# A change to a kernel

A Trainium2 kernel in raw Bass. Each change is traced through the code before it is run; then its result is given, and at the end why.

## The inputs

From the reference program:

~~~python
kernel_name = 'mk_macaron_d1_jaxref_r8_a5b7fc'
~~~

The reference program's inputs, by name, type and shape:

~~~text
L0_attn_x: float32 [1, 1024, 256]
L0_attn_Wq: float32 [256, 256]
L0_attn_Wk: float32 [256, 256]
L0_attn_Wv: float32 [256, 256]
L0_attn_Wo: float32 [256, 256]
L0_attn_norm_w: float32 [256]
L0_ffn_gate_w: float32 [16, 256]
L0_ffn_sgate_w: float32 [1, 256]
L0_ffn_w13: float32 [16, 352, 256]
L0_ffn_w2: float32 [16, 256, 176]
L0_ffn_shared_gate_up_w: float32 [1408, 256]
L0_ffn_shared_down_w: float32 [256, 704]
~~~

## The kernel

This version passes the check below. Parts that the changes do not touch are left out, as marked.

~~~python
import math
from contextlib import ExitStack
import numpy as np
import concourse.bass as bass
from concourse import mybir
F32 = mybir.dt.float32
F32R = mybir.dt.float32r
I32 = mybir.dt.int32
ALU = mybir.AluOpType
ACT = mybir.ActivationFunctionType
AX = mybir.AxisListType
P = 128
N = 1024
D = 256
KD = D // P
NT = N // P
HALF = 512
# ... lines 18 to 35 stand in the diff
NX, NY = 6, 4
ZR = 4
ZEROS = (NA - 1) * (NT + 1) + 1
# ... lines 39 to 48 stand in the diff
    a = a.unsqueeze(axis)
    shape = list(a.shape)
    shape[axis] = n
    return a.broadcast_to(shape)
def macaron(nc, x, w13, w2a, w2b, wsh1, wsh2, wgate, wkqv, woT, normw, consts, iconsts, out):
    ctx = ExitStack()
    def sb(name, shape, dt=F32):
        return ctx.enter_context(nc.sbuf_tensor(name, shape, dt))
    def sem(name):
        return ctx.enter_context(nc.semaphore(name))
    with ctx:
        ps = ctx.enter_context(nc.psum_tensor("ps", [P, 8, HALF], F32))
        slots_dram = nc.dram_tensor("slots", [SLOTS, ROW], F32, kind="Internal").ap()
        sums_dram = [[nc.dram_tensor(f"sums{f}_{a}", [N + P, D], F32, kind="Internal").ap() for a in range(NA)]
                     for f in range(2)]
        cst = sb("cst", [P, C_ALL])
        ics = sb("ics", [P, I_ALL], I32)
        X = sb("X", [P, NT, D])
        XR = sb("XR", [P, NT, ROW])
        XT = sb("XT", [P, KD, N])
        WH = sb("WH", [P, NE, KD, 2 * FE], F32R)
# ... lines 70 to 92 left out
        WS2 = sb("WS2", [P, NJ, D])
        WG = sb("WG", [P, KD, NC])
        WA = aside(KD, 3 * D)
        WO = aside(NH, D)
        nw = sb("nw", [P, NH])
# ... lines 98 to 103 stand in the diff
        st6 = sb("st6", [P, NT, 6])
        mv = sb("mv", [P, NT, 2])
        lnv = sb("lnv", [P, NT])
        rstd = sb("rstd", [P, NT])
        lg = sb("lg", [P, NT, NE])
        ex = sb("ex", [P, NT, NE])
        pr = sb("pr", [P, NT, NE])
        m8 = sb("m8", [P, NT, 8])
        t1 = sb("t1", [P, NT])
        t2 = sb("t2", [P, NT])
# ... lines 114 to 120 stand in the diff
        low = sb("low", [P, NE])
        high = sb("high", [P, NE])
        pos = sb("pos", [P, NT, TOPK], I32)
        cmp = sb("cmp", [P, TL, NE])
        v1 = sb("v1", [P, TL])
# ... lines 126 to 131 stand in the diff
                with nc.sbuf_tensor("ht", [P, 2, D], F32R) as ht_all:
                    with nc.sbuf_tensor("hl", [P, 2, D], F32R) as hl_all:
# ... lines 134 to 136 left out
        AR_HM = 4 * HALF + 2 * FE
        AR_YS = AR_HM + 2 * HM
        ar = sb("ar", [P, AR_YS + ZR * ROW])
        def area(at, n):
            return ar[:, at:at + n]
# ... lines 142 to 148 stand in the diff
        blank = area(AR_YS, ZR * ROW)
        back = aside(8 * (NA - 1), D)
        acb = [back[:, 4 * i:4 * i + 4, :].rearrange("p (a t) n -> p a t n", a=NA - 1) for i in range(NT // 2)]
        A = area(0, 2 * N).rearrange("p (h n) -> p h n", h=NH)
# ... lines 153 to 155 left out
        V = back[:, 0:NT, :]
# ... lines 157 to 160 left out
        U = [area(AR_YS + i * NH * P, NH * P).rearrange("p (h n) -> p h n", h=NH) for i in range(2)]
        ST = [aside(NH, P) for _ in range(3)]
        lf, ls, lm, G = (area(4 * HALF + i * NH * NT, NH * NT).rearrange("p (h t) -> p h t", h=NH) for i in range(4))
        SM = [aside(NH * P) for _ in range(3)]
        OT = [aside(NH, P) for _ in range(4)]
        Os = [cmp[:, p * 16:(p + 1) * 16, :].rearrange("p t e -> p (t e)").rearrange("p (h n) -> p h n", h=NH) for p in range(2)]
        rl = sb("rl", [P, NT])
        rr = sb("rr", [P, NT])
# ... lines 169 to 176 stand in the diff
        dump_no = ics[:, I_DUMP:I_DUMP + TL]
        s_x = [sem(f"s_x{q}") for q in range(4)]
        s_cst, s_ics, s_wg, s_ws, s_ws2, s_w2, s_wa, s_wo, s_fill, s_zero, s_zero2, s_init, s_out = (
            sem(n) for n in "s_cst s_ics s_wg s_ws s_ws2 s_w2 s_wa s_wo s_fill s_zero s_zero2 s_init s_out".split())
        s_we = [sem(f"s_we{q}") for q in range(NE // 4)]
        s_wh, s_wl, s_xl = (sem(n) for n in "s_wh s_wl s_xl".split())
# ... lines 183 to 190 stand in the diff
            sem(n) for n in "s_tx s_xtc s_l1 s_sil s_hma s_hm s_ht s_htc s_hl s_l2 s_y".split())
        s_sum = [sem(f"s_sum{a}") for a in range(NA)]
        s_acb = [sem(f"s_acb{i}") for i in range(NT // 2)]
        s_back, s_xa, s_xb, s_xu = sem("s_back"), sem("s_xa"), sem("s_xb"), sem("s_xu")
        a_kp, a_qp, a_sk, a_s2, a_sq, a_q, a_wo = (sem("a_" + n) for n in "kp qp sk s2 sq q wo".split())
        a_steps, a_L, a_K, a_A, a_e = (sem("a_" + n) for n in "steps L K A e".split())
# ... lines 197 to 202 left out
                eng.wait_ge(s, v)
        def half(h):
# ... lines 205 to 214 stand in the diff
        def ups(f, u):
            return (NJ - 1) * (2 * f + u // NJ) + min(u % NJ + 1, NJ - 1)
# ... lines 217 to 222 left out
        def _(sp):
# ... lines 224 to 227 left out
            sp.dma_start(cst[:, :], consts).then_inc(s_cst, 16)
            sp.dma_start(WG[:, :, :], wgate).then_inc(s_wg, 16)
            load_x(2)
            load_x(3)
            sp.dma_start(ics[:, :], iconsts).then_inc(s_ics, 16)
# ... lines 233 to 242 stand in the diff
                sp.dma_start(WR[:, e:e + 4, :, :], w13[e:e + 4].rearrange("e k p n -> p e k n")).then_inc(s_we[e // 4], 16)
            sp.wait_ge(s_w2z, 2)
# ... lines 245 to 250 stand in the diff
                sp.dma_start(rows, spread(blank[:, 0:3 * D], 1, (NT + 1) // 3)).then_inc(s_zero, 16)
            def meanwhile(i):
                if i < ZEROS:
                    a, t = divmod(i + NT, NT + 1)
                    sp.dma_start(sums_dram[1][a][tok(t), :], zeros[:, 0:D]).then_inc(s_zero2, 16)
            for f in range(2):
                if f == 1:
                    sp.wait_ge(s_xu, NT)
# ... lines 259 to 273 stand in the diff
                    sp.wait_ge(s_sum[a], 16 * turns_of(a) * (f + 1))
                for q in range(NT // 2):
                    for a in range(LATE):
                        rows = sums_dram[f][a][0:N, :].rearrange("(p t) n -> p t n", p=P)[:, 2 * q:2 * q + 2, :]
                        sp.dma_start(acb[q][:, a, :, :], rows).then_inc(s_acb[q], 16)
# ... lines 279 to 290 left out
        def _(pe):
            def keep_warm(n, bank):
                for _ in range(n):
                    pe.matmul(ps[:, bank, :], warm[:, 0:P], warm[:, :], start=True, stop=True)
            def turned(c, t):
                pe.wait_ge(s_xn, NT * c + t + 1)
                wait(pe, s_xc, NT * c + t - (1 if c < 2 else 0))
                for k in range(KD):
                    mm = pe.transpose(ps[:, t_bank(c, t), k * P:(k + 1) * P], XR[:, t, k * P:(k + 1) * P], ident)
                mm.then_inc(s_tp, 1)
# ... lines 301 to 314 stand in the diff
                    pe.wait_ge(s_ws, 32)
                if u == 2:
                    pe.wait_ge(s_ws2, 32)
                wait(pe, s_uh, UNITS * f + u - 1)
                last = j == NJ - 1
                for k in range(KD):
                    mm = pe.matmul(ps[:, 4 + u % 2, :], WS1[:, k, 2 * j, :], XT[:, k, half(h)],
                                   start=k == 0, stop=k == KD - 1)
                mm.then_inc(s_ug, 1)
                if not last:
                    for k in range(KD):
                        mm = pe.matmul(ps[:, 6 + u % 2, :], WS1[:, k, 2 * j + 1, :], XT[:, k, half(h)],
                                       start=k == 0, stop=k == KD - 1)
                    mm.then_inc(s_uu, 1)
            def unit_out(f, u):
                h, j = u // NJ, u % NJ
# ... lines 331 to 340 stand in the diff
                    mm = pe.matmul(ps[:, 2 * h + i // 2, i % 2 * D:(i % 2 + 1) * D], Hs[u % 2][rows, tok(i)], WS2[rows, j, :],
                                   start=first and i % 2 == 0, stop=done, skip_group_check=True)
                mm.then_inc(s_u2, 1)
            def slot_turn(f, i):
                pe.wait_ge(s_xs[i % NX], 16 * (len(range(i % NX, TL, NX)) * f + i // NX + 1))
# ... lines 346 to 349 left out
                for k in range(KD):
                    mm = pe.transpose(ps[:, i % 2, k * P:(k + 1) * P], xs[i % NX][:, k * P:(k + 1) * P], ident)
                mm.then_inc(s_tx, 1)
            def slot_in(f, i, e):
                if i == 0:
# ... lines 355 to 361 stand in the diff
                for k in range(KD):
                    token = xt[i % 2][:, k * P:(k + 1) * P]
                    pe.matmul(to, token, WH[:, bass.ds(e, 1), k, :].rearrange("p a n -> p (a n)"), start=k == 0, stop=False)
                    pe.matmul(to, token, WL[:, bass.ds(e, 1), k, :].rearrange("p a n -> p (a n)"), start=False, stop=False)
                pe.wait_ge(s_xl, TL * f + i + 1)
                for k in range(KD):
                    mm = pe.matmul(to, xl[i % 2][:, k * P:(k + 1) * P], WH[:, bass.ds(e, 1), k, :].rearrange("p a n -> p (a n)"),
# ... lines 369 to 376 left out
            def slot_out(f, i, e):
# ... lines 378 to 395 left out
                pe.matmul(to, lo[:, P:2 * P], W2B[:, bass.ds(e, 1), :].rearrange("p a n -> p (a n)"), start=False, stop=True).then_inc(s_l2, 1)
            def expert(i):
                return nc.values_load(tab[0:1, i:i + 1], engines=[mybir.EngineType.PE], min_val=0, max_val=NE - 1,
                                      skip_runtime_bounds_check_because="a count of tiles, held at the last expert's number")
            def ffn(f):
# ... lines 401 to 419 stand in the diff
                e[0] = expert(0)
                slot_turn(f, 0)
                keep_warm(8, 6)
                for i in range(TL + 2):
                    if i < TL:
                        slot_in(f, i, e[i])
                    if i + 1 < TL:
                        e[i + 1] = expert(i + 1)
                        slot_turn(f, i + 1)
                    if 1 <= i <= TL:
# ... lines 430 to 437 stand in the diff
            def attention():
                def project(h, e, cols, bank, done):
                    for k in range(KD):
                        mm = pe.matmul(ps[:, bank + 2 * h + e, :], WA[:, k, cols + e * P:cols + (e + 1) * P], XT[:, k, half(h)],
# ... lines 442 to 504 left out
                def product(t):
# ... lines 506 to 512 left out
                    for k in range(NH):
# ... lines 514 to 519 stand in the diff
                        kv(i - 1)
# ... lines 521 to 530 left out
                    if 5 <= i < NT + 5:
                        turned(2, i - 5)
# ... lines 533 to 539 stand in the diff
            attention()
            ffn(1)
        @block.scalar
        def _(act):
            chain = [0]
            def rates(c, t, n):
                some = slice(t, t + n)
# ... lines 547 to 550 left out
            def copied(c, t):
                act.wait_ge(s_tp, NT * c + t + 1)
                src = ps[:, t_bank(c, t), 0:D].rearrange("p (k n) -> p k n", k=KD)
                act.activation(XT[:, :, tok(t)], src, ACT.Copy).then_inc(s_xc, 1)
            def norm(c):
                rates(c, 0, 2)
# ... lines 557 to 572 stand in the diff
                rows = slice(0, LAST if u % NJ == NJ - 1 else P)
                act.activation(Sg[u % 2][rows, :], ps[rows, 4 + u % 2, :], ACT.Silu).then_inc(s_usi, 1)
            def slots(f):
                def turned(i):
                    act.wait_ge(s_tx, TL * f + i + 1)
                    wait(act, s_l1, TL * f + i - 1)
                    act.activation(xt[i % 2], ps[:, i % 2, 0:D], ACT.Copy).then_inc(s_xtc, 1)
# ... lines 580 to 606 left out
            def part2(u):
                some = PARTED2.get(u, (0, 0))
                for e in range(*some):
                    if e == 0:
                        act.wait_ge(s_w2q, 32)
                    wait(act, s_w2d, e - 1)
# ... lines 613 to 619 stand in the diff
            def part(u):
                for e in range(*PARTED.get(u, (0, 0))):
                    if e % 4 == 0:
                        act.wait_ge(s_we[e // 4], 16)
                    act.activation(WH[:, e, :, :], WR[:, e, :, :], ACT.Copy).then_inc(s_wh, 1)
# ... lines 625 to 638 stand in the diff
                for h in range(2):
                    for e in range(NH):
                        act.wait_ge(a_kp, 2 * h + e + 1)
                        act.activation(A[:, e, half(h)], ps[:, 2 * h + e, :], ACT.Sigmoid).then_inc(a_sk, 1)
# ... lines 643 to 701 left out
                step(2)
# ... lines 703 to 708 stand in the diff
            act.preload_act_table_set("natural_log_exp_and_others")
            attention()
            ffn(1)
        @block.gpsimd
# ... lines 713 to 721 stand in the diff
                            in_=XR[:, t, :], in_offset=None).then_inc(s_disp, 16)
                    if f == 1 and t in (2, 5):
                        pool.wait_ge(s_disp, 16 * TOPK * (NT * f + t + 1))
            def gather_sums(f):
                pool.wait_ge((s_zero, s_zero2)[f], 16 * (NA, ZEROS)[f])
                pool.wait_ge(s_init, 16 * (f + 1))
                for i in range(TL):
                    a = TABLE[i]
                    pool.wait_ge(s_y, TL * f + i + 1)
                    wait(pool, s_sum[a], 16 * (turns_of(a) * f + turns_of(a, i)))
# ... lines 732 to 737 stand in the diff
                    pool.memset(SM[a][:, :], 0.0).then_inc(a_steps, 1)
# ... lines 739 to 776 left out
        def _(dve):
            chain = [0]
            def link(ins):
                chain[0] += 1
                ins.then_inc(s_chain, 1)
                dve.wait_ge(s_chain, chain[0])
            def experts(a):
                return spread(a, 2, NE)
            def stats(c, t):
# ... lines 786 to 793 left out
                link(dve.bn_stats(st6[:, t, :], X[:, t, :]))
                dve.bn_aggr(mv[:, t, :], st6[:, t, :]).then_inc(s_mv, 1)
            def scale(c, t):
# ... lines 797 to 811 stand in the diff
                    dve.wait_ge(s_uu, ups(f, u))
                wait(dve, s_u2, UNITS * f + u - 1)
                if u % NJ < NJ - 1:
                    ins = dve.tensor_tensor(Hs[u % 2], ps[:, 6 + u % 2, :], Sg[u % 2], ALU.mult)
                else:
                    ins = dve.tensor_tensor(Hs[u % 2][0:LAST, :], ps[LAST:P, 4 + u % 2, :], Sg[u % 2][0:LAST, :], ALU.mult)
                ins.then_inc(s_uh, 1)
            def part(f, u):
                for e in range(*PARTED.get(u, (0, 0))):
                    if f == 0:
                        dve.wait_ge(s_wh, e + 1)
                    elif e % 4 == 0:
                        dve.wait_ge(s_we[e // 4], 32)
                    dve.tensor_tensor(WL[:, e, :, :], WR[:, e, :, :], WH[:, e, :, :].bitcast(F32), ALU.subtract).then_inc(s_wl, 1)
            def part2(f, u):
                if f == 0:
                    for e in range(*PARTED2.get(u, (0, 0))):
# ... lines 829 to 835 stand in the diff
                        elif e == 0:
                            dve.wait_ge(s_w2, 32)
                        some = slice(e, e + W2_STEP)
                        dve.tensor_tensor(W2L[:, some, :], W2R[:, some, :], W2H[:, some, :].bitcast(F32), ALU.subtract).then_inc(s_w2l, 1)
            def shared_sum(t):
                dve.scalar_tensor_tensor(X[:, t, :], ps[:, t // 2, t % 2 * D:(t % 2 + 1) * D], gate[:, t:t + 1],
                                         X[:, t, :], ALU.mult, ALU.add).then_inc(s_xsh, 1)
            def shared_sums(f, h, units):
# ... lines 844 to 895 stand in the diff
                    link(dve.tensor_reduce(to, cmp[:, :, :], AX.X, ALU.add))
                if f > 0:
# ... lines 898 to 903 stand in the diff
                dve.tensor_tensor(valid[:, :], v1[:, :], v2[:, :], ALU.subtract).then_inc(s_tab, 1)
            def slots(f):
                def expert(i):
                    return nc.values_load(tab[0:1, i:i + 1], engines=[mybir.EngineType.DVE], min_val=0, max_val=NE - 1,
                                          skip_runtime_bounds_check_because="a count of tiles, held at the last expert's number")
                def hidden(i, e):
                    dve.wait_ge(s_xs[i % NX], 16 * (len(range(i % NX, TL, NX)) * f + i // NX + 1))
                    row = xs[i % NX]
# ... lines 912 to 919 left out
                def turned(i):
                    dve.wait_ge(s_htc, TL * f + i + 1)
                    wait(dve, s_l2, TL * f + i - 1)
                    dve.tensor_tensor(hl[i % 2], ps[:, 6 + i % 2, 0:2 * P], ht[i % 2].bitcast(F32), ALU.subtract).then_inc(s_hl, 1)
# ... lines 924 to 943 left out
            def combine(f, t):
                done = s_xa if f == 0 else s_xb
                if f == 1:
                    dve.wait_ge(s_back, 32)
                    dve.wait_ge(s_acb[t // 2], 32 * LATE)
                    for a in range(LATE):
                        wait(dve, s_xb, LATE * t + a if a > 0 else 0)
                        dve.tensor_tensor(X[:, t, :], X[:, t, :], acb[t // 2][:, a, t % 2, :], ALU.add).then_inc(s_xb, 1)
                if t >= NT // 2:
                    dve.wait_ge(s_u2, UNITS * (f + 1))
# ... lines 954 to 976 stand in the diff
                numbers()
                for h in range(2):
                    dve.wait_ge(a_s2, 2 * h + 2)
                    dve.tensor_scalar(K[:, :, half(h)], E1[:, :, half(h)], -1.0, 1.0, ALU.mult, ALU.add).then_inc(a_K, 1)
# ... lines 981 to 1028 left out
                for i in range(NT + 4):
# ... lines 1030 to 1037 left out
                        values(i + 2)
                    if 3 <= i < NT + 3:
# ... lines 1040 to 1045 stand in the diff
            dve.memset(ones[:, :], 1.0)
            dve.memset(eps_ln[:, :], LN_EPS)
# ... lines 1048 to 1062 stand in the diff
    def tiles(w):
        return np.ascontiguousarray(w.reshape(-1, P, w.shape[1]).transpose(1, 0, 2))
# ... lines 1065 to 1069 left out
    s, t = np.arange(P)[:, None], np.arange(P)[None, :]
    tri = (s <= t).astype(np.float32)
    c = np.zeros((P, C_ALL), np.float32)
    c[:, C_ID:C_ID + P] = np.eye(P)
# ... lines 1074 to 1081 stand in the diff
    ic[:, I_TOK:I_TOK + NT] = s * NT + np.arange(NT)
    ic[:, I_DUMP:I_DUMP + TL] = N + s
    return {
        "x": tiles(a["L0_attn_x"][0]),
# ... lines 1086 to 1107 left out
~~~

## The check

Each version is built for the chip and then run in the instruction-level simulator with its race detector on. The run must end, and the outputs must be finite and agree with the reference within bounds. A version can fail by a data race, a semaphore race, a deadlock, NaN or inf, wrong values, a read of memory that it has not written, or a refusal by the build. The simulator fills memory that was never written with NaN and refuses most reads of bytes that still belong to an earlier tile.

## Change 1, to the kernel above

~~~diff
--- before.py
+++ after.py
@@ -18,18 +18,19 @@
 NE, TOPK = 16, 4
 FE, FS = 176, 704
 KE = FE // 2
-PARTED = {3: (0, 3), 4: (3, 6), 5: (6, 9), 6: (9, 13), 7: (13, NE)}
+PARTED = {2: (0, 4), 3: (4, 8), 4: (8, 12), 5: (12, NE)}
 FA, RB = P, P // 2
 FB = FE - FA
 W2_STEP = 4
-PARTED2 = {8: (0, 8), 9: (8, NE)}
+PARTED2 = {6: (0, 8), 7: (8, NE)}
 HM = FA + 2 * RB
 NC = NE + 1
 CH = 64
 NH = 2
 LN_EPS, RMS_EPS = 1e-5, 1e-6
 TL = (TOPK * N + NE * (P - 1)) // P
-SLOTS = TL * P
+CAP = N + P
+SLOTS = NE * CAP + P
 R_CF, R_ID, ROW = D, D + NE, D + NE + 4
 NA = 3
 TABLE = [i % NA for i in range(TL)]
@@ -39,10 +40,14 @@
 NJ = 6
 LAST = FS - (NJ - 1) * P
 UNITS = 2 * NJ
-FRONT = UNITS - 1
+FRONT = (9, 8)
+HT = NT // 2
 SHARED = NT + NT // 2
-C_ID, C_TRI, C_LE, C_SE, C_ST, C_SLOT, C_TILE = 0, 128, 384, 512, 640, 768, 768 + TL
-C_ALL = C_TILE + TL
+C_ID, C_TRI, C_LE, C_SE, C_ST, C_SLOT = 0, 128, 384, 512, 512 + HT * NE, 512 + 2 * HT * NE
+C_TILE = C_SLOT + TL
+C_BASE = C_TILE + TL
+C_ALL = C_BASE + NE
+RK = 256
 I_TOK, I_DUMP = 0, NT
 I_ALL = NT + TL
 def spread(a, axis, n):
@@ -98,6 +103,7 @@
         eps_ln = sb("eps_ln", [P, 1])
         eps_rms = sb("eps_rms", [P, 1])
         one = sb("one", [P, 1])
+        mark = sb("mark", [P, 1])
         ones = sb("ones", [P, P])
         zeros = sb("zeros", [P, ROW])
         warm = sb("warm", [P, HALF], mybir.dt.bfloat16)
@@ -114,7 +120,7 @@
         sgt = sb("sgt", [P, NT])
         gate = sb("gate", [P, NT])
         gt = sb("gt", [P, NT, NE])
-        upto = sb("upto", [P, NE, NT])
+        upto = [sb(f"upto{h}", [P, NE, HT]) for h in range(2)]
         ti = sb("ti", [P, NE], I32)
         tf = sb("tf", [P, NE])
         cum = sb("cum", [P, NE])
@@ -126,6 +132,8 @@
         v2 = sb("v2", [P, TL])
         valid = sb("valid", [P, TL], I32)
         tab = sb("tab", [P, TL], I32)
+        first_row = sb("first_row", [P, TL], I32)
+        last_row = sb("last_row", [P, NE], I32)
         idx = sb("idx", [P, TL], I32)
         with nc.sbuf_tensor("xt", [P, 2, D], F32R) as xt_all:
             with nc.sbuf_tensor("xl", [P, 2, D], F32R) as xl_all:
@@ -142,7 +150,7 @@
         Sg = [area(h * HALF, HALF) for h in range(2)]
         Hs = [area((2 + h) * HALF, HALF) for h in range(2)]
         sg = [area(4 * HALF + h * FE, FE) for h in range(2)]
-        eq, ce = (area(4 * HALF + 2 * FE - (2 - i) * NT * NE, NT * NE).rearrange("p (t e) -> p t e", e=NE) for i in range(2))
+        eq, ce, by_e = (area(4 * HALF + 2 * FE - (3 - i) * HT * NE, HT * NE).rearrange("p (t e) -> p t e", e=NE) for i in range(3))
         hm = [area(AR_HM + h * HM, HM) for h in range(2)]
         xs = [XR[:, i, :] for i in range(NX)]
         ys = [area(AR_YS + i * D, D) for i in range(NY)]
@@ -169,8 +177,9 @@
         ident = cst[:, C_ID:C_ID + P]
         tri2 = cst[:, C_TRI:C_TRI + NH * P].bitcast(I32)
         minus_later = cst[:, C_LE:C_LE + P]
-        scan_e = cst[:, C_SE:C_SE + P]
-        scan_t = cst[:, C_ST:C_ST + P]
+        scan_e = cst[:, C_SE:C_SE + HT * NE]
+        scan_t = cst[:, C_ST:C_ST + HT * NE]
+        base1 = cst[:, C_BASE:C_BASE + NE]
         slot_no = cst[:, C_SLOT:C_SLOT + TL]
         tile_no = cst[:, C_TILE:C_TILE + TL]
         token_no = ics[:, I_TOK:I_TOK + NT]
@@ -183,8 +192,9 @@
         s_w2z, s_w2q, s_w2h, s_w2l, s_w2b, s_w2t, s_w2d = (sem(n) for n in "s_w2z s_w2q s_w2h s_w2l s_w2b s_w2t s_w2d".split())
         s_set, s_ids = sem("s_set"), sem("s_ids")
         s_mv, s_ln, s_rs, s_xn, s_tp, s_xc = (sem(n) for n in "s_mv s_ln s_rs s_xn s_tp s_xc".split())
-        s_lg, s_lgc, s_ex, s_sgx, s_sel, s_rank, s_pos, s_disp, s_tab, s_chain = (
-            sem(n) for n in "s_lg s_lgc s_ex s_sgx s_sel s_rank s_pos s_disp s_tab s_chain".split())
+        s_lg, s_lgc, s_ex, s_sgx, s_sel, s_rank, s_pos, s_disp, s_last, s_tab, s_chain = (
+            sem(n) for n in "s_lg s_lgc s_ex s_sgx s_sel s_rank s_pos s_disp s_last s_tab s_chain".split())
+        s_added = sem("s_added")
         s_ug, s_uu, s_usi, s_uh, s_u2, s_xsh = (sem(n) for n in "s_ug s_uu s_usi s_uh s_u2 s_xsh".split())
         s_xs = [sem(f"s_xs{i}") for i in range(NX)]
         s_tx, s_xtc, s_l1, s_sil, s_hma, s_hm, s_ht, s_htc, s_hl, s_l2, s_y = (
@@ -205,10 +215,16 @@
             return slice(h * HALF, (h + 1) * HALF)
         def tok(t):
             return slice(t * P, (t + 1) * P)
+        def tiles_of(h):
+            return slice(HT * h, HT * (h + 1))
         def quarter(q):
             return slice(q * D, (q + 1) * D)
         def t_bank(c, t):
             return (t % 2, 6 + t % 2, 3)[c]
+        def logits_bank(f, h):
+            return 5 if f == 1 and h == 1 else 2
+        def ranks_bank(f, h):
+            return 4 if f == 1 and h == 0 else 3
         B_KT, B_SC, B_KV, B_Y = 4, 5, 6, 7
         def rates_to(c, t):
             return NT // 2 * c + (t // 2 + 1 if c < 2 else t + 1)
@@ -233,10 +249,7 @@
             sp.dma_start(WS1[:, :, 0:4, :], wsh1[:, :, 0:4, :]).then_inc(s_ws, 16)
             sp.dma_start(WS2[:, 0:2, :], wsh2[:, 0:2, :]).then_inc(s_ws, 16)
             sp.wait_ge(s_set, 1)
-            fill = slots_dram.rearrange("(p t) n -> p (t n)", p=P)
-            most = TL // ZR * ZR * ROW
-            sp.dma_start(fill[:, 0:most].rearrange("p (t n) -> p t n", n=ZR * ROW), spread(blank, 1, TL // ZR)).then_inc(s_fill, 16)
-            sp.dma_start(fill[:, most:], blank[:, 0:TL % ZR * ROW]).then_inc(s_fill, 16)
+            sp.dma_start(slots_dram[NE * CAP:, :], zeros[:, :]).then_inc(s_fill, 16)
             sp.dma_start(WS1[:, :, 4:, :], wsh1[:, :, 4:, :]).then_inc(s_ws2, 16)
             sp.dma_start(WS2[:, 2:, :], wsh2[:, 2:, :]).then_inc(s_ws2, 16)
             for e in range(0, NE, 4):
@@ -245,6 +258,14 @@
             for at in (0, RB):
                 sp.dma_start(W2Q[at:at + FB, :, :], w2b).then_inc(s_w2q, 16)
             sp.dma_start(W2R[:, :, :], w2a).then_inc(s_w2, 16)
+            def row(of, i):
+                return nc.values_load(of[0:1, i:i + 1], engines=[mybir.EngineType.SP], min_val=0, max_val=NE * CAP,
+                                      skip_runtime_bounds_check_because="a row of an expert's, held at the last ones")
+            def tails(f):
+                sp.wait_ge(s_last, f + 1)
+                for e in range(NE):
+                    sp.dma_start(slots_dram[bass.ds(row(last_row, e), P), :], zeros[:, :]).then_inc(s_fill, 16)
+            tails(0)
             sp.dma_start(sums_dram[0][0][N:N + P, :], zeros[:, 0:D]).then_inc(s_zero, 16)
             for a in range(1, NA):
                 rows = sums_dram[0][a][:, :].rearrange("(p t) n -> p (t n)", p=P).rearrange("p (t n) -> p t n", n=3 * D)
@@ -259,15 +280,19 @@
                     for e in range(0, NE, 4):
                         sp.dma_start(WR[:, e:e + 4, :, :], w13[e:e + 4].rearrange("e k p n -> p e k n")).then_inc(s_we[e // 4], 16)
                     sp.dma_start(W2R[:, :, :], w2a).then_inc(s_w2, 16)
+                    tails(1)
+                sp.wait_ge(s_tab, f + 1)
+                sp.wait_ge(s_fill, 16 * (1 + NE * (f + 1)))
                 sp.wait_ge(s_disp, 16 * NT * TOPK * (f + 1))
                 for i in range(TL):
                     wait(sp, s_hm, TL * f + i - NX + 1)
-                    sp.dma_start(xs[i % NX], slots_dram[tok(i), :]).then_inc(s_xs[i % NX], 16)
+                    sp.dma_start(xs[i % NX], slots_dram[bass.ds(row(first_row, i), P), :]).then_inc(s_xs[i % NX], 16)
                     if i == NX - 1:
                         sp.wait_ge(s_xsh, SHARED * f + NT)
                         sp.dma_start(sums_dram[f][0][0:N, :].rearrange("(p t) n -> p t n", p=P), X[:, :, :]).then_inc(s_init, 16)
                     if f == 0 and i >= NX:
                         meanwhile(i - NX)
+                sp.wait_ge(s_added, f + 1)
                 sp.wait_ge(s_sum[LATE], 16 * turns_of(LATE) * (f + 1))
                 sp.dma_start(X[:, :, :], sums_dram[f][LATE][0:N, :].rearrange("(p t) n -> p t n", p=P)).then_inc(s_back, 16)
                 for a in range(LATE):
@@ -301,14 +326,20 @@
             def logits(f, t):
                 pe.wait_ge(s_xc, NT * 2 * f + t + 1)
                 for k in range(KD):
-                    mm = pe.matmul(ps[:, 2, t * NC:(t + 1) * NC], XT[:, k, tok(t)], WG[:, k, :], start=k == 0, stop=k == KD - 1)
-                if t == NT - 1:
+                    mm = pe.matmul(ps[:, logits_bank(f, t // HT), t * NC:(t + 1) * NC], XT[:, k, tok(t)], WG[:, k, :], start=k == 0, stop=k == KD - 1)
+                if t % HT == HT - 1:
                     mm.then_inc(s_lg, 1)
-            def ranks(f):
-                pe.wait_ge(s_sel, f + 1)
-                pe.matmul(ps[:, 3, 0:NT * NE], ones[:, :], upto[:, :, :].rearrange("p e t -> p t e"), start=True, stop=False)
-                pe.matmul(ps[:, 3, 0:NT * NE], minus_later, gt[:, :, :].rearrange("p t e -> p (t e)"), start=False, stop=True)
-                pe.matmul(ps[:, 3, NT * NE:NT * NE + NE], ones[:, :], upto[:, :, NT - 1], start=True, stop=True).then_inc(s_rank, 1)
+            def ranks(f, h):
+                pe.wait_ge(s_sel, 2 * f + h + 1)
+                if h == 1:
+                    count = ps[:, 3, RK + NT * NE:RK + NT * NE + NE]
+                    pe.matmul(count, ones[:, :], upto[0][:, :, HT - 1], start=True, stop=False)
+                    pe.matmul(count, ones[:, :], upto[1][:, :, HT - 1], start=False, stop=True)
+                to = ps[:, ranks_bank(f, h), RK + h * HT * NE:RK + (h + 1) * HT * NE]
+                pe.matmul(to, ones[:, :], upto[h][:, :, :].rearrange("p e t -> p t e"), start=True, stop=False)
+                if h == 1:
+                    pe.matmul(to, ones[:, :], spread(upto[0][:, :, HT - 1], 1, HT), start=False, stop=False)
+                pe.matmul(to, minus_later, gt[:, tiles_of(h), :].rearrange("p t e -> p (t e)"), start=False, stop=True).then_inc(s_rank, 1)
             def unit_in(f, u):
                 h, j = u // NJ, u % NJ
                 if u == 0:
@@ -331,10 +362,10 @@
                 if u == 0:
                     pe.wait_ge(s_xc, NT * (2 * f + 1))
                 if u == NJ:
-                    pe.wait_ge(s_pos, f + 1)
-                if u == FRONT:
+                    pe.wait_ge(s_tab, f + 1)
+                if u == FRONT[f]:
                     pe.wait_ge(s_y, TL * (f + 1))
-                first, done = j == 0 or u == FRONT, j == NJ - 1 or u == FRONT - 1
+                first, done = j == 0 or u == FRONT[f], j == NJ - 1 or u == FRONT[f] - 1
                 pe.wait_ge(s_uh, UNITS * f + u + 1)
                 rows = slice(0, LAST if j == NJ - 1 else P)
                 for i in range(4):
@@ -355,7 +386,7 @@
                     pe.wait_ge(s_wl, NE * (f + 1))
                 pe.wait_ge(s_xtc, TL * f + i + 1)
                 if i < 2:
-                    pe.wait_ge(s_uh, UNITS * f + FRONT)
+                    pe.wait_ge(s_uh, UNITS * f + FRONT[f])
                 else:
                     pe.wait_ge(s_hm, TL * f + i - 1)
                 to = ps[:, 4 + i % 2, 0:2 * FE]
@@ -401,19 +432,35 @@
                 if f == 0:
                     pe.wait_ge(s_cst, 16)
                     pe.wait_ge(s_wg, 16)
-                    for t in range(NT + 1):
-                        if t < NT:
+                    for t in range(HT + 1):
+                        if t < HT:
                             turned(0, t)
                         if t > 0:
                             logits(0, t - 1)
-                unit_in(f, 0)
-                ranks(f)
-                unit_in(f, 1)
-                unit_out(f, 0)
-                for u in range(2, FRONT):
+                    unit_in(0, 0)
+                    ranks(0, 0)
+                    unit_in(0, 1)
+                    for t in range(HT, NT + 1):
+                        if t < NT:
+                            turned(0, t)
+                        if t > HT:
+                            logits(0, t - 1)
+                    unit_out(0, 0)
+                    unit_in(0, 2)
+                    ranks(0, 1)
+                else:
+                    pe.wait_ge(s_pos, 3)
+                    unit_in(1, 0)
+                    ranks(1, 1)
+                    pe.wait_ge(s_sgx, 4)
+                    unit_in(1, 1)
+                    unit_out(1, 0)
+                    unit_in(1, 2)
+                unit_out(f, 1)
+                for u in range(3, FRONT[f]):
                     unit_in(f, u)
                     unit_out(f, u - 1)
-                unit_out(f, FRONT - 1)
+                unit_out(f, FRONT[f] - 1)
                 keep_warm((6, 18)[f], 6)
                 pe.wait_ge(s_tab, f + 1)
                 e = [None] * TL
@@ -430,8 +477,8 @@
                         slot_hidden(f, i - 1)
                     if i >= 2:
                         slot_out(f, i - 2, e[i - 2])
-                unit_in(f, FRONT)
-                for u in range(FRONT + 1, UNITS):
+                unit_in(f, FRONT[f])
+                for u in range(FRONT[f] + 1, UNITS):
                     unit_in(f, u)
                     unit_out(f, u - 1)
                 unit_out(f, UNITS - 1)
@@ -514,6 +561,8 @@
                         mm = pe.matmul(ps[:, B_Y, D:D + 1], Os[t % 2][:, k, :], ones[:, 0:1], start=k == 0, stop=k == NH - 1)
                     mm.then_inc(f_y, 1)
                 for i in range(NT + 6):
+                    if i == NT + 3:
+                        ranks(1, 0)
                     if i < NT:
                         turn_k(i)
                     if 1 <= i < NT:
@@ -533,7 +582,7 @@
                     if i >= 6:
                         logits(1, i - 6)
                     if i >= NT + 1:
-                        keep_warm(3, B_SC)
+                        keep_warm(3, B_KV)
             pe.wait_ge(s_set, 1)
             keep_warm(6, 3)
             ffn(0)
@@ -557,16 +606,18 @@
                 for q in range(1, 4):
                     copied(c, 2 * q - 2)
                     copied(c, 2 * q - 1)
+                    if c == 0 and 2 * q == HT:
+                        router(0, 0)
                     rates(c, 2 * q, 2)
                 if c > 0:
                     act.preload_act_table(ACT.Sigmoid)
                 for t in range(NT - 2, NT):
                     copied(c, t)
-            def router(f):
-                act.wait_ge(s_lgc, f + 1)
-                act.activation(ex[:, :, :], lg[:, :, :], ACT.Exp).then_inc(s_ex, 1)
-                sgate = ps[:, 2, 0:NT * NC].rearrange("p (t c) -> p t c", c=NC)[:, :, NE]
-                act.activation(sgt[:, :], sgate, ACT.Exp, scale=-1.0).then_inc(s_sgx, 1)
+            def router(f, h):
+                act.wait_ge(s_lgc, 2 * f + h + 1)
+                act.activation(ex[:, tiles_of(h), :], lg[:, tiles_of(h), :], ACT.Exp).then_inc(s_ex, 1)
+                sgate = ps[:, logits_bank(f, h), 0:NT * NC].rearrange("p (t c) -> p t c", c=NC)[:, tiles_of(h), NE]
+                act.activation(sgt[:, tiles_of(h)], sgate, ACT.Exp, scale=-1.0).then_inc(s_sgx, 1)
             def unit(f, u):
                 act.wait_ge(s_ug, UNITS * f + u + 1)
                 wait(act, s_uh, UNITS * f + u - 1)
@@ -613,7 +664,7 @@
                     act.activation(w2t[e % 2][RB:P, :], W2Q[RB:P, e, :], ACT.Copy).then_inc(s_w2t, 1)
                 for e in range(*some, W2_STEP):
                     act.activation(W2B[0:RB, e:e + W2_STEP, :], W2Q[0:RB, e:e + W2_STEP, :], ACT.Copy).then_inc(s_w2b, 1)
-                if u == FRONT - 1:
+                if u == FRONT[0] - 1:
                     act.wait_ge(s_w2, 16)
                     for e in range(0, NE, W2_STEP):
                         act.activation(W2H[:, e:e + W2_STEP, :], W2R[:, e:e + W2_STEP, :], ACT.Copy).then_inc(s_w2h, 1)
@@ -625,14 +676,15 @@
             def ffn(f):
                 if f == 0:
                     norm(0)
-                router(f)
-                for u in range(FRONT):
+                    unit(0, 0)
+                router(f, 1)
+                for u in range(1 - f, FRONT[f]):
                     unit(f, u)
                     if f == 0:
                         part(u)
                         part2(u)
                 slots(f)
-                for u in range(FRONT, UNITS):
+                for u in range(FRONT[f], UNITS):
                     unit(f, u)
             def attention():
                 norm(1)
@@ -703,6 +755,8 @@
                 decays(3)
                 for i in range(3, NT + 5):
                     step(i)
+                    if i == NT + 1:
+                        router(1, 0)
             act.preload_act_table_set("natural_log_exp_and_others")
             act.wait_ge(s_set, 1)
             ffn(0)
@@ -713,9 +767,8 @@
         def _(pool):
             def dispatch(f):
                 pool.wait_ge(s_ids, f + 1)
-                pool.wait_ge(s_fill, 32)
-                pool.wait_ge(s_pos, f + 1)
                 for t in range(NT):
+                    pool.wait_ge(s_pos, 2 * f + t // HT + 1)
                     for r in range(TOPK):
                         pool.indirect_dma_start(
                             out=slots_dram[:, :], out_offset=bass.IndirectOffsetOnAxis(ap=pos[:, t, r:r + 1], axis=0),
@@ -732,6 +785,7 @@
                     pool.indirect_dma_start(
                         out=sums_dram[f][a][:, :], out_offset=bass.IndirectOffsetOnAxis(ap=idx[:, i:i + 1], axis=0),
                         in_=ys[i % NY], in_offset=None, compute_op=ALU.add).then_inc(s_sum[a], 16)
+                pool.memset(mark[:, :], 0.0).then_inc(s_added, 1)
             def attention():
                 pool.wait_ge(s_l1, TL)
                 for a in range(3):
@@ -797,15 +851,15 @@
                 dve.wait_ge(s_rs, rates_to(c, t))
                 dve.wait_ge(s_mv, NT * c + t + 1)
                 dve.tensor_scalar(XR[:, t, 0:D], X[:, t, :], mv[:, t, 0:1], rstd[:, t:t + 1], ALU.subtract, ALU.mult).then_inc(s_xn, 1)
-            def norm(c, added):
-                for t in range(NT):
+            def norm(c, tiles, added):
+                for t in tiles:
                     added(t)
                     stats(c, t)
-                    if t >= 2 and t % 2 == 0:
+                    if t > tiles[0] and t % 2 == 0:
                         scale(c, t - 2)
                         scale(c, t - 1)
-                scale(c, NT - 2)
-                scale(c, NT - 1)
+                scale(c, tiles[-1] - 1)
+                scale(c, tiles[-1])
             def unit(f, u):
                 dve.wait_ge(s_usi, UNITS * f + u + 1)
                 if u % NJ < NJ - 1:
@@ -829,7 +883,7 @@
                         dve.wait_ge(s_w2t, e + 1)
                         dve.tensor_tensor(W2B[RB:P, e, :], W2Q[RB:P, e, :], w2t[e % 2][RB:P, :].bitcast(F32),
                                           ALU.subtract).then_inc(s_w2d, 1)
-                if u == FRONT - 1:
+                if u == FRONT[f] - 1:
                     for e in range(0, NE, W2_STEP):
                         if f == 0:
                             dve.wait_ge(s_w2h, e // W2_STEP + 1)
@@ -844,52 +898,58 @@
                 dve.wait_ge(s_u2, UNITS * f + units)
                 for i in range(4):
                     shared_sum(4 * h + i)
-            def choose(f):
-                dve.wait_ge(s_lg, f + 1)
-                logit = ps[:, 2, 0:NT * NC].rearrange("p (t c) -> p t c", c=NC)[:, :, 0:NE]
-                link(dve.tensor_reduce(t1[:, :], logit, AX.X, ALU.max))
-                dve.tensor_tensor(lg[:, :, :], logit, experts(t1[:, :]), ALU.subtract).then_inc(s_lgc, 1)
-                dve.wait_ge(s_ex, f + 1)
-                link(dve.tensor_reduce(t1[:, :], ex[:, :, :], AX.X, ALU.add))
-                link(dve.reciprocal(t2[:, :], t1[:, :]))
-                link(dve.tensor_tensor(pr[:, :, :], ex[:, :, :], experts(t2[:, :]), ALU.mult))
-                for t in range(NT - 1):
-                    dve.max(m8[:, t, :], pr[:, t, :])
-                link(dve.max(m8[:, NT - 1, :], pr[:, NT - 1, :]))
-                kth = experts(m8[:, :, TOPK - 1])
-                dve.tensor_tensor(gt[:, :, :], pr[:, :, :], kth, ALU.is_gt)
-                link(dve.tensor_tensor(eq[:, :, :], pr[:, :, :], kth, ALU.is_equal))
-                dve.tensor_reduce(t1[:, :], gt[:, :, :], AX.X, ALU.add)
-                link(dve.tensor_tensor_scan(ce[:, :, :].rearrange("p t e -> p (t e)"), scan_e,
-                                            eq[:, :, :].rearrange("p t e -> p (t e)"), 0.0, ALU.mult, ALU.add))
-                link(dve.tensor_tensor(lg[:, :, :], ce[:, :, :], experts(t1[:, :]), ALU.add))
-                link(dve.scalar_tensor_tensor(ex[:, :, :], lg[:, :, :], float(TOPK), eq[:, :, :], ALU.is_le, ALU.mult))
-                link(dve.tensor_tensor(gt[:, :, :], gt[:, :, :], ex[:, :, :], ALU.add))
-                link(dve.tensor_copy(ce[:, :, :].rearrange("p t e -> p (t e)").rearrange("p (e t) -> p e t", t=NT),
-                                     gt[:, :, :].rearrange("p t e -> p e t")))
-                dve.tensor_tensor_scan(upto[:, :, :].rearrange("p e t -> p (e t)"), scan_t,
-                                       ce[:, :, :].rearrange("p t e -> p (t e)"), 0.0, ALU.mult, ALU.add).then_inc(s_sel, 1)
-                dve.scalar_tensor_tensor(XR[:, :, R_CF:R_CF + NE], pr[:, :, :], 0.5, gt[:, :, :], ALU.mult, ALU.mult)
-                dve.wait_ge(s_sgx, f + 1)
-                link(dve.tensor_scalar(t2[:, :], sgt[:, :], 1.0, 2.0, ALU.add, ALU.mult))
-                link(dve.reciprocal(gate[:, :], t2[:, :]))
-            def places(f):
-                dve.wait_ge(s_rank, f + 1)
-                count = ps[:, 3, NT * NE:NT * NE + NE]
+            def choose(f, h):
+                some = tiles_of(h)
+                dve.wait_ge(s_lg, 2 * f + h + 1)
+                logit = ps[:, logits_bank(f, h), 0:NT * NC].rearrange("p (t c) -> p t c", c=NC)[:, some, 0:NE]
+                link(dve.tensor_reduce(t1[:, some], logit, AX.X, ALU.max))
+                dve.tensor_tensor(lg[:, some, :], logit, experts(t1[:, some]), ALU.subtract).then_inc(s_lgc, 1)
+                dve.wait_ge(s_ex, 2 * f + h + 1)
+                link(dve.tensor_reduce(t1[:, some], ex[:, some, :], AX.X, ALU.add))
+                link(dve.reciprocal(t2[:, some], t1[:, some]))
+                link(dve.tensor_tensor(pr[:, some, :], ex[:, some, :], experts(t2[:, some]), ALU.mult))
+                for t in range(HT * h, HT * (h + 1)):
+                    ins = dve.max(m8[:, t, :], pr[:, t, :])
+                link(ins)
+                kth = experts(m8[:, some, TOPK - 1])
+                dve.tensor_tensor(gt[:, some, :], pr[:, some, :], kth, ALU.is_gt)
+                link(dve.tensor_tensor(eq, pr[:, some, :], kth, ALU.is_equal))
+                dve.tensor_reduce(t1[:, some], gt[:, some, :], AX.X, ALU.add)
+                link(dve.tensor_tensor_scan(ce.rearrange("p t e -> p (t e)"), scan_e,
+                                            eq.rearrange("p t e -> p (t e)"), 0.0, ALU.mult, ALU.add))
+                link(dve.tensor_tensor(lg[:, some, :], ce, experts(t1[:, some]), ALU.add))
+                link(dve.scalar_tensor_tensor(ex[:, some, :], lg[:, some, :], float(TOPK), eq, ALU.is_le, ALU.mult))
+                link(dve.tensor_tensor(gt[:, some, :], gt[:, some, :], ex[:, some, :], ALU.add))
+                link(dve.tensor_copy(by_e.rearrange("p t e -> p (t e)").rearrange("p (e t) -> p e t", t=HT),
+                                     gt[:, some, :].rearrange("p t e -> p e t")))
+                dve.tensor_tensor_scan(upto[h][:, :, :].rearrange("p e t -> p (e t)"), scan_t,
+                                       by_e.rearrange("p t e -> p (t e)"), 0.0, ALU.mult, ALU.add).then_inc(s_sel, 1)
+                dve.scalar_tensor_tensor(XR[:, some, R_CF:R_CF + NE], pr[:, some, :], 0.5, gt[:, some, :], ALU.mult, ALU.mult)
+                dve.wait_ge(s_sgx, 2 * f + h + 1)
+                link(dve.tensor_scalar(t2[:, some], sgt[:, some], 1.0, 2.0, ALU.add, ALU.mult))
+                link(dve.reciprocal(gate[:, some], t2[:, some]))
+            def places(f, h):
+                some = tiles_of(h)
+                dve.wait_ge(s_rank, 2 * f + h + 1)
+                rank = ps[:, ranks_bank(f, h), RK + h * HT * NE:RK + (h + 1) * HT * NE].rearrange("p (t e) -> p t e", e=NE)
+                link(dve.tensor_tensor(lg[:, some, :], rank, spread(base1, 1, HT), ALU.add))
+                link(dve.tensor_tensor(ex[:, some, :], lg[:, some, :], gt[:, some, :], ALU.mult))
+                for t in range(HT * h, HT * (h + 1)):
+                    ins = dve.max(m8[:, t, :], ex[:, t, :])
+                link(ins)
+                dve.tensor_scalar(pos[:, some, :], m8[:, some, 0:TOPK], -1.0, None, ALU.add).then_inc(s_pos, 1)
+            def counts(f):
+                dve.wait_ge(s_rank, 2 * f + 2)
+                count = ps[:, 3, RK + NT * NE:RK + NT * NE + NE]
+                dve.scalar_tensor_tensor(last_row[:, :], count, -1.0, base1, ALU.add, ALU.add).then_inc(s_last, 1)
                 link(dve.tensor_scalar(ti[:, :], count, float(P - 1), None, ALU.add))
                 link(dve.tensor_scalar(ti[:, :], ti[:, :], 7, None, ALU.logical_shift_right))
                 link(dve.tensor_copy(tf[:, :], ti[:, :]))
                 link(dve.tensor_tensor_scan(cum[:, :], ones[:, 0:NE], tf[:, :], 0.0, ALU.mult, ALU.add))
                 link(dve.tensor_tensor(low[:, :], cum[:, :], tf[:, :], ALU.subtract))
                 link(dve.tensor_scalar(low[:, :], low[:, :], float(P), None, ALU.mult))
-                rank = ps[:, 3, 0:NT * NE].rearrange("p (t e) -> p t e", e=NE)
-                link(dve.tensor_tensor(lg[:, :, :], rank, spread(low[:, :], 1, NT), ALU.add))
-                link(dve.scalar_tensor_tensor(ex[:, :, :], lg[:, :, :], 1.0, gt[:, :, :], ALU.add, ALU.mult))
-                for t in range(NT - 1):
-                    dve.max(m8[:, t, :], ex[:, t, :])
-                link(dve.max(m8[:, NT - 1, :], ex[:, NT - 1, :]))
                 dve.tensor_tensor(high[:, :], low[:, :], count, ALU.add)
-                dve.tensor_scalar(pos[:, :, :], m8[:, :, 0:TOPK], -1.0, None, ALU.add).then_inc(s_pos, 1)
+                link(dve.tensor_scalar(tf[:, :], tf[:, :], float(-P), float(CAP), ALU.mult, ALU.add))
             def tables(f):
                 def ge(to, number, limit):
                     link(dve.tensor_tensor(cmp[:, :, :], spread(number, 2, NE), spread(limit, 1, TL), ALU.is_ge))
@@ -898,6 +958,10 @@
                     dve.wait_ge(s_sum[TABLE[TL - 1]], 16 * turns_of(TABLE[TL - 1]) * f)
                 dve.tensor_copy(idx[:, :], dump_no)
                 ge(v1[:, :], tile_no, cum[:, :])
+                link(dve.tensor_tensor(cmp[:, :, :], cmp[:, :, :], spread(tf[:, :], 1, TL), ALU.mult))
+                link(dve.tensor_reduce(v2[:, :], cmp[:, :, :], AX.X, ALU.add))
+                link(dve.scalar_tensor_tensor(v2[:, :], tile_no, float(P), v2[:, :], ALU.mult, ALU.add))
+                dve.tensor_scalar(first_row[:, :], v2[:, :], float(NE * CAP), None, ALU.min)
                 link(dve.tensor_scalar(tab[:, :], v1[:, :], float(NE - 1), None, ALU.min))
                 ge(v1[:, :], slot_no, low[:, :])
                 ge(v2[:, :], slot_no, high[:, :])
@@ -954,23 +1018,29 @@
                     dve.wait_ge(done, LATE * (t + 1))
                     shared_sum(t)
             def ffn(f):
-                choose(f)
-                places(f)
-                unit(f, 0)
-                unit(f, 1)
+                if f == 0:
+                    unit(0, 0)
+                    choose(0, 1)
+                    unit(0, 1)
+                    places(0, 1)
+                else:
+                    choose(1, 1)
+                    places(1, 1)
+                    unit(1, 0)
+                    unit(1, 1)
+                counts(f)
                 tables(f)
-                for u in range(2, NJ + 1):
-                    unit(f, u)
-                    part(f, u)
-                shared_sums(f, 0, NJ)
-                for u in range(NJ + 1, FRONT):
+                for u in range(2, FRONT[f]):
                     unit(f, u)
                     part(f, u)
                     part2(f, u)
-                shared_sums(f, 1, FRONT)
+                    if u == NJ:
+                        shared_sums(f, 0, NJ)
+                shared_sums(f, 1, FRONT[f])
                 slots(f)
-                for u in range(FRONT, UNITS):
-                    unit(f, u)
+                if f == 0:
+                    for u in range(FRONT[f], UNITS):
+                        unit(f, u)
             def numbers():
                 dve.tensor_copy(XR[:, :, R_ID:R_ID + 1].bitcast(I32), token_no.unsqueeze(2)).then_inc(s_ids, 1)
             def attention():
@@ -1040,6 +1110,10 @@
                         stats(2, i - 3)
                     if i >= 4:
                         scale(2, i - 4)
+                    if i == NT + 1:
+                        choose(1, 0)
+                    if i == NT + 2:
+                        places(1, 0)
             dve.memset(blank, 0.0)
             dve.memset(zeros[:, :], 0.0)
             dve.memset(warm[:, :], 0.0)
@@ -1048,15 +1122,21 @@
             dve.memset(eps_rms[:, :], RMS_EPS)
             dve.memset(one[:, :], 1.0).then_inc(s_set, 1)
             dve.memset(XR[:, :, R_ID:ROW], 0.0)
-            norm(0, lambda t: None)
+            norm(0, range(HT), lambda t: None)
             dve.wait_ge(s_ics, 16)
             numbers()
             dve.wait_ge(s_cst, 16)
+            choose(0, 0)
+            places(0, 0)
+            norm(0, range(HT, NT), lambda t: None)
             ffn(0)
-            norm(1, lambda t: combine(0, t))
+            norm(1, range(NT), lambda t: combine(0, t))
             attention()
             ffn(1)
             for t in range(NT):
+                if t < 2:
+                    unit(1, FRONT[1] + 2 * t)
+                    unit(1, FRONT[1] + 2 * t + 1)
                 combine(1, t)
 def layout(inputs):
     a = {k: np.asarray(v) for k, v in inputs.items()}
@@ -1074,8 +1154,10 @@
     c[:, C_TRI:C_TRI + P] = tri
     c[:, C_TRI + P:C_TRI + 2 * P] = tri
     c[:, C_LE:C_LE + P] = -(s >= t).astype(np.float32)
-    c[:, C_SE:C_SE + P] = t % NE != 0
-    c[:, C_ST:C_ST + P] = t % NT != 0
+    half = np.arange(HT * NE)
+    c[:, C_SE:C_SE + HT * NE] = half % NE != 0
+    c[:, C_ST:C_ST + HT * NE] = half % HT != 0
+    c[:, C_BASE:C_BASE + NE] = np.arange(NE) * CAP + 1
     c[:, C_SLOT:C_SLOT + TL] = np.arange(TL) * P + s
     c[:, C_TILE:C_TILE + TL] = np.arange(TL)
     ic = np.zeros((P, I_ALL), np.int32)
~~~

### Trace

1. The diff in order.
- Constants: `PARTED`, `PARTED2`, `FRONT=(9,8)`, `CAP=1152`, `SLOTS=16*1152+128`, and the columns of `cst`.
- Buffers: `mark`, `upto` in halves, `first_row`, `last_row`, and `eq/ce/by_e` in `ar`.
- Semaphores: `s_last` and `s_added`. The bank helpers follow.
- SP: one zero fill, `tails`, and row addresses taken from registers.
- PE: half `logits`, half `ranks`, a new unit order, and `keep_warm` on bank 6.
- ACT: `router` per half. Pool: a finer `s_pos` wait, no `s_fill` wait, and a mark.
- DVE: `choose`, `places`, `counts`, `tables`, and the last units moved into the final loop. Layout: constants.

2. Constants and space. `C_SE`=512, `C_ST`=576, `C_SLOT`=640, TL=6128//128=47, `C_TILE`=687, `C_BASE`=734, `C_ALL`=750. The old width was 862, so `cst` shrinks by 448 bytes. The added tables are 47, 16 and 1 words. Space closes.

3. Do the row numbers hold? `base1`=1152e+1. For half 0, `ones` over `upto` gives the inclusive count and `minus_later` removes partitions s>=t, leaving a rank from 0. Half 1 also adds `upto[0][:, :, HT-1]`. `places` adds `base1`, masks with `gt`, takes the top 4 and subtracts 1, giving 1152e+rank. `last_row`=count-1+1152e+1=1152e+count. With count at most 1024, the 128 tail rows end inside the expert's 1152.

4. Does `first_row` meet unwritten DRAM? With `tf`=1152-128·tiles, summed over experts with `cum`<=i, plus 128i, tile i starts at 1152e+128·(i-low tiles). Its rows are dispatched rows or one of the 128 tail rows. Beyond the last tile the value is cut to 18432, where `zeros` was written, and 18432+128 equals `SLOTS`. Every row read is written, so NaN is excluded here.

5. Order on `slots_dram`. The Trainium skill's DMA page leaves only the completion semaphore as order between DMAs. SP waits `s_tab`, then `s_fill` at 16·17=272 for f=0 and 16·33=528 for f=1, both full totals at that point, then all of `s_disp`. Do tails race with dispatch, which lost its fill wait? By step 3 their addresses are disjoint. For f=1, both follow DVE work that comes after every f=0 `s_xs` read. No overlapping pair is found.

6. Register loads. `last_row` is written by the instruction that raises `s_last`, and SP waits `f+1`. `first_row` precedes several linked instructions and `s_tab`. Rewriting them in f=1 follows DVE's consumption of f=0's 47 row loads, each issued after its register load. Closed.

7. First FFN, half 0. PE runs `turned` 0..3 and `logits` 0..3, raising `s_lg` to 1. ACT's `rates(0,2,2)` at q=1 lets DVE scale 2 and 3; at q=2 `router(0,0)` runs. DVE `choose(0,0)` raises `s_lgc`, waits `s_ex` 1, and raises `s_sel` to 1. `unit_in(0,0)` needs only `XT` tiles 0..3. No cycle.

8. Can `logits(0,4)` collide in bank 2 with half 0's readers? `turned(0,4)` waits `s_xn` 5, which DVE raises after `choose(0,0)` has waited `s_sgx` 1. Both readers are finished. The same wait covers `places(0,0)` in bank 3 before `ranks(0,1)`.

9. Half 1. DVE does `unit(0,0)`, `choose(0,1)`, `unit(0,1)`, `places(0,1)`. ACT does unit 0, `router(0,1)`, unit 1. PE does `unit_out(0,0)` (`s_uh` 1), `unit_in(0,2)` (`s_uh` 1), `ranks(0,1)` (`s_sel` 2), `unit_out(0,1)` (`s_uh` 2). `s_ws2` loads are issued before SP blocks in `tails(0)`. No cycle appears.

10. Accumulation bits. In `ranks(·,1)` the count group at columns 384..399 closes before the rank group starts at 320. The skill's PSUM page says `first_mm` clears bits but not data, so the finished count survives. `unit_out` at u=6 reaches banks 2 and 3 only after `s_tab`, which follows the count reads.

11. `FRONT`. For f=0, units 9,10,11 follow the slots; for f=1, 8..11. `first` is true at `FRONT`, `done` at `FRONT-1`, and the split sums are added by `shared_sums` and `combine`. Unit 9 uses banks 5 and 7, unit 8 uses 4 and 6. Slots leave their last l1 data in 4 and 5 and transposes in 6 and 7, and the later products depend on their evacuated values; the exact waits of `slot_out` are left out. `s_xsh` stays 8+4 per pass.

12. Final DVE loop. `unit(1,8)`, `unit(1,9)`, `combine(1,0)`, then units 10 and 11. Unit 10 waits `s_u2` 21, so `unit_out(1,8)` must be done; PE needs only `s_y` 94 and `s_uh` 21, both past. `combine(1,0)` waits on DMAs that do not need units 10 and 11. `combine(1,4)` waits 24, after all units. No deadlock.

13. Second routing inside attention. DVE at i=9 has scaled tile 5; PE at i=9 needs `s_xn` 21 and reaches `logits(1,3)`. DVE `places(1,0)` at i=10 needs `s_rank` 3 from PE at i=11. Before it PE needs tile 5 scaled, already done, and ACT's copy of tile 4. DVE then scales tile 7 at i=11. The printed parts advance; ACT's `step` body is left out.

14. Banks there. Ranks go to bank 4, and `pe.wait_ge(s_pos, 3)` precedes `unit_in(1,0)` in bank 4. Logits half 1 in bank 5 are read by DVE before `s_sel` 4 and by ACT before `s_sgx` 4; both precede `unit_in(1,1)`. Warmups moved to bank 6, so they do not overwrite logits. The last attention readers of banks 5 and 6 are in left-out lines.

15. Do `eq`, `ce` and `by_e` at 2208..2399 hit attention data? The printed `lf, ls, lm, G` occupy 2048..2111 and `A` ends at 2048. `hm` starts at 2400. No printed overlap; some aliases are left out.

16. `PARTED` 2..5 and `PARTED2` 6..7 fall below both `FRONT` values, and `W2L` for f=1 is made at u=7. `WR` reload is issued before `tails(1)`. `s_added` reaches f+1 after each gather. Pool dispatch of tiles 4..7 waits `s_pos` 2f+2, with `XR` coefficients written earlier on DVE. Closed.

17. Forecast: a pass is expected. The riskiest new access is the routing of half 0 during attention, closed on the printed side by `pe.wait_ge(s_pos, 3)`. The remaining risk is a bank race with attention's tail.

Verdict before the run: it passes the check (chance of passing: 72 in 100).

### Result

The version passed the check.

## Why change 1 passed

A near version failed with a data race:

~~~text
PsumBankConflict: PSUM bank conflict (core 0): DVE READ(ps) and the earlier PE WRITE(ps) both use PSUM bank 3, partitions 0-31, and nothing orders them: the earlier instruction is PE instruction #61 and engine DVE is only synchronized with PE instructions through #59.
Prior Instruction I-1349 :  PE Matmult out=[dt.float32@ps_set+1920:[[4096, 128], [1, 16]]] in=[dt.float32@upto1_set+3:[[64, 128], [4, 16]], dt.float32@ones_set:[[128, 128], [1, 128]]] start_tensor_calc=False stop_tensor_calc=True tile_size=(128, 128) tile_position=(0, 0)  update:S[s_cnt]++1
[cut]
~~~

From that version to this one (the hunks that bear on the fault; 6 others are left out):

~~~diff
--- before.py
+++ after.py
@@ -193,6 +193,6 @@
         s_set, s_ids = sem("s_set"), sem("s_ids")
         s_mv, s_ln, s_rs, s_xn, s_tp, s_xc = (sem(n) for n in "s_mv s_ln s_rs s_xn s_tp s_xc".split())
-        s_lg, s_lgc, s_ex, s_sgx, s_sel, s_rank, s_cnt, s_pos, s_disp, s_last, s_tab, s_chain = (
-            sem(n) for n in "s_lg s_lgc s_ex s_sgx s_sel s_rank s_cnt s_pos s_disp s_last s_tab s_chain".split())
+        s_lg, s_lgc, s_ex, s_sgx, s_sel, s_rank, s_pos, s_disp, s_last, s_tab, s_chain = (
+            sem(n) for n in "s_lg s_lgc s_ex s_sgx s_sel s_rank s_pos s_disp s_last s_tab s_chain".split())
         s_added = sem("s_added")
         s_ug, s_uu, s_usi, s_uh, s_u2, s_xsh = (sem(n) for n in "s_ug s_uu s_usi s_uh s_u2 s_xsh".split())
@@ -323,18 +327,18 @@
                 pe.wait_ge(s_xc, NT * 2 * f + t + 1)
                 for k in range(KD):
-                    mm = pe.matmul(ps[:, 2, t * NC:(t + 1) * NC], XT[:, k, tok(t)], WG[:, k, :], start=k == 0, stop=k == KD - 1)
+                    mm = pe.matmul(ps[:, logits_bank(f, t // HT), t * NC:(t + 1) * NC], XT[:, k, tok(t)], WG[:, k, :], start=k == 0, stop=k == KD - 1)
                 if t % HT == HT - 1:
                     mm.then_inc(s_lg, 1)
             def ranks(f, h):
                 pe.wait_ge(s_sel, 2 * f + h + 1)
-                to = ps[:, 3, RK + h * HT * NE:RK + (h + 1) * HT * NE]
+                if h == 1:
+                    count = ps[:, 3, RK + NT * NE:RK + NT * NE + NE]
+                    pe.matmul(count, ones[:, :], upto[0][:, :, HT - 1], start=True, stop=False)
+                    pe.matmul(count, ones[:, :], upto[1][:, :, HT - 1], start=False, stop=True)
+                to = ps[:, ranks_bank(f, h), RK + h * HT * NE:RK + (h + 1) * HT * NE]
                 pe.matmul(to, ones[:, :], upto[h][:, :, :].rearrange("p e t -> p t e"), start=True, stop=False)
                 if h == 1:
                     pe.matmul(to, ones[:, :], spread(upto[0][:, :, HT - 1], 1, HT), start=False, stop=False)
                 pe.matmul(to, minus_later, gt[:, tiles_of(h), :].rearrange("p t e -> p (t e)"), start=False, stop=True).then_inc(s_rank, 1)
-                if h == 1:
-                    count = ps[:, 3, RK + NT * NE:RK + NT * NE + NE]
-                    pe.matmul(count, ones[:, :], upto[0][:, :, HT - 1], start=True, stop=False)
-                    pe.matmul(count, ones[:, :], upto[1][:, :, HT - 1], start=False, stop=True).then_inc(s_cnt, 1)
             def unit_in(f, u):
                 h, j = u // NJ, u % NJ
@@ -934,5 +940,5 @@
                 dve.tensor_scalar(pos[:, some, :], m8[:, some, 0:TOPK], -1.0, None, ALU.add).then_inc(s_pos, 1)
             def counts(f):
-                dve.wait_ge(s_cnt, f + 1)
+                dve.wait_ge(s_rank, 2 * f + 2)
                 count = ps[:, 3, RK + NT * NE:RK + NT * NE + NE]
                 dve.scalar_tensor_tensor(last_row[:, :], count, -1.0, base1, ALU.add, ALU.add).then_inc(s_last, 1)
~~~

The likeliest break is PSUM bank 3 in `ranks(f, 1)`. It holds the rank columns from 320 and the count columns from 384. `places(f, 1)` reads the ranks after `s_rank` 2f+2, and `counts(f)` reads the counts after the same value. The two count matmuls are now issued first, and `s_rank` rises on the last matmul, the `minus_later` one. The TensorE page says matmuls complete in program order, so that increment covers every PE write to the bank. The next printed write, `unit_out` at u=6, waits for `s_tab`.

In the near version the `minus_later` matmul raised `s_rank` first. Two count matmuls followed, and only `counts` waited for `s_cnt`. The message fits: output offset 1920 is 3·512+384, its update is `s_cnt`, and DVE is synchronized through PE #59 while the write is #61. The DVE side is likely the rank read in `places(f, 1)`. Its columns differ from the counts', but the PSUM page's rule is that engines are kept apart by bank and quadrant, not by address. The kernel before change 1 had `s_rank` on the count matmul, its last.

The new bank helpers and the `s_pos` 3 and `s_sgx` 4 waits cover other pairs; no run shown tests their removal.

The trace in hindsight. The forecast was right. Steps 8, 10 and 14 carried it. Step 10 saw that the counts are issued before the ranks, but used this only for the accumulation bits; it never asked whether DVE's rank read could meet a count matmul in bank 3, which is the near version's fault. Recounted: `C_ALL` 750, `s_fill` totals 272 and 528, row limit 18432, `s_u2` 21, `s_y` 94 all hold. Steps 11, 13, 14 and 15 leaned in part on left-out lines (`slot_out`, `step`, attention's last readers, aliases). The pass settles those doubts for the simulated run, not for the chip.

To carry over. When a change splits or reorders matmuls that share a PSUM bank, check that the semaphore releasing another engine's read sits on the last matmul into that bank and quadrant, or that PE waits for that read before its later matmuls there, even where the columns differ.
